# A change to a kernel

A Trainium2 kernel in raw Bass. Each change is traced through the code before it is run; then its result is given, and at the end why.

## The inputs

The reference program's inputs, by name, type and shape:

~~~text
x: float32 [4, 512, 512]
ctx_1024: float32 [4, 512, 256]
L0_xattn_in_proj_w: float32 [512, 256]
L0_xattn_conv_w: float32 [512, 4]
L0_xattn_conv_b: float32 [512]
L0_xattn_x_proj_w: float32 [48, 512]
L0_xattn_dt_proj_w: float32 [512, 16]
L0_xattn_dt_proj_b: float32 [512]
L0_xattn_A_log: float32 [512, 16]
L0_xattn_D: float32 [512]
L0_ffn_wa: float32 [512, 16]
L0_ffn_rg: float32 [16, 512, 256]
L0_ffn_rgb: float32 [16, 256]
L0_ffn_rw1: float32 [16, 512, 256]
L0_ffn_rb1: float32 [16, 256]
L0_ffn_rw2: float32 [16, 256, 512]
L0_ffn_rb2: float32 [16, 512]
L0_ffn_sg: float32 [2, 512, 256]
L0_ffn_sgb: float32 [2, 256]
L0_ffn_sw1: float32 [2, 512, 256]
L0_ffn_sb1: float32 [2, 256]
L0_ffn_sw2: float32 [2, 256, 512]
L0_ffn_sb2: float32 [2, 512]
~~~

## The kernel

This version passes the check below. Parts that the changes do not touch are left out, as marked.

~~~python
from contextlib import ExitStack
import concourse.bass as bass
from concourse import mybir
F32 = mybir.dt.float32
F32R = mybir.dt.float32r
I32 = mybir.dt.int32
U32 = mybir.dt.uint32
ALU = mybir.AluOpType
ACT = mybir.ActivationFunctionType
AX_X = mybir.AxisListType.X
P = 128
BANK = 512
B, L, D = 4, 512, 512
DM, DI, DS, DR, DC = 256, 512, 16, 16, 4
E, SH, F, TOPK = 16, 2, 256, 2
T = B * L
NT = T // P
LT = L // P
EC = DI // P
KC = D // P
MC = DM // P
FC = F // P
STEPS = B * DS
NBLK = (T * TOPK + E * (P - 1)) // P
SLOTS = 4
RING = 4
CROWS = 8
AHEAD = 3
GROUP = NT // 2
XD = DR + 2 * DS
EPS = 1e-5
def kernel_body(nc, x, ctx_t, in_proj_t, conv_w, conv_b, x_proj_t, dt_proj_t, dt_b,
                               a_log, d_skip, wa, r_up, r_b1, r_down, r_b2, s_up, s_bg, s_b1,
                               s_down, s_b2, out):
    xn_dram = nc.dram_tensor("xn_scratch", [T + P, D], F32, kind="Internal").ap()
    cm_dram = nc.dram_tensor("cm_rows", [B, DS, L], F32, kind="Internal").ap()
    with ExitStack() as ctx:
        def sb(name, shape, dt=F32):
            return ctx.enter_context(nc.sbuf_tensor(name, shape, dt))
        def sem(name):
            return ctx.enter_context(nc.semaphore(name))
        ps = ctx.enter_context(nc.psum_tensor("ps", [P, 8, BANK], F32))
        r0 = sb("r0", [P, 10240])
        with ExitStack() as first:
            mem = first.enter_context(nc.sbuf_tensor("mem", [P, 3 * EC * T], F32))
            acc = first.enter_context(nc.sbuf_tensor("acc", [P, NT, DI], F32))
        split = sb("split", [P, 3 * EC * T])
        acc_again = sb("acc_again", [P, NT * DI])
        ru, rd, rt = (mem[:, i * EC * T:(i + 1) * EC * T] for i in range(3))
        split_u, split_d, split_t = (split[:, i * EC * T:(i + 1) * EC * T] for i in range(3))
        def view(region, start, *shape):
            n = 1
            for s in shape:
                n *= s
            v = region[:, start:start + n]
            if len(shape) == 2:
                v = v.rearrange("p (a b) -> p a b", b=shape[1])
            if len(shape) == 3:
                v = v.rearrange("p (a b c) -> p a b c", b=shape[1], c=shape[2])
            return v
# ... lines 61 to 71 left out
        PROJ_BANK = (0, 1, 4, 5)
        DT_BANK = (6, 7)
        TURN_BANK = ((0, 1, 4, 5), (0, 1, 4, 5), (0, 1, 4, 5), (6, 7, 4, 5))
# ... lines 75 to 78 left out
        def on_pool(k):
            return range(EC) if k % 2 else range(EC - 1)
        def pool_units(k):
            return (EC - 1) * k + k // 2
        def vector_units(k):
            return (k + 1) // 2
        A_TILES = range(LT - 1)
        Y_BANK = 4
# ... lines 87 to 89 left out
        SIDE_BANK = (4, 5, 6, 7)
        x_head, x_rest = (tuple(view(split_u, (2 * i + part) * KC * L, KC, L) for i in range(2)) for part in range(2))
        UPS, DOWNS = SH * KC * 2 * F, SH * FC * D
        HALF = UPS // SH // 2
# ... lines 94 to 101 left out
        GATE_BANK = ((0, 1, 2, 3), SIDE_BANK, SIDE_BANK, SIDE_BANK)
        SPLIT_AT = {2 * DS + 8: 0, 2 * DS + 11: 1, 2 * DS + 14: 2, 3 * DS + 1: 3, 3 * DS + 8: 4, 3 * DS + 11: 5}
        def one_pass(ap):
            return ap.bitcast(F32R)
        UP = KC * 2 * F
        up_w = view(r0, 0, SLOTS, UP)
        xg = view(r0, 10240 - RING * D, RING, D)
        B1_AT = EC * T - E // 2 * D
        B2_AT = B1_AT + E * 2 * F
        LATE_AT = B2_AT + E * D
        down_w = view(mem, 0, SLOTS, FC * D).rearrange("p s (c d) -> p s c d", c=FC)
        b2_all = view(mem, B2_AT, E, D)
        xgt = view(split, LATE_AT, 2, D)
        hyt = view(mem, LATE_AT + 4 * D, 2, F)
        b1_all = view(mem, B1_AT, E, 2 * F)
        hb = view(mem, LATE_AT + 2 * D, 2, 2 * F)
        hg = view(mem, LATE_AT + 4 * D + 4 * F, 2, F)
        hy = view(mem, LATE_AT + 4 * D + 6 * F, 2, F)
        ident = sb("ident", [P, P])
        before = sb("before", [P, P])
        ones = sb("ones", [P, P])
        xproj_sb = sb("xproj_sb", [P, EC, XD])
# ... lines 124 to 165 left out
        with ExitStack() as listing:
            blk_val = listing.enter_context(nc.sbuf_tensor("blk_val", [P, 2, GROUP, 2 * NBLK], F32))
        blk_val_again = sb("blk_val_again", [P, 2 * GROUP * 2 * NBLK])
# ... lines 169 to 180 left out
        y_sb = (sg[:, 0], sg[:, 1], sb2_sb[:, 0], sb2_sb[:, 1])
# ... lines 182 to 185 left out
        blk_hot = blk_cmp[:].rearrange("p j e -> p (j e)")[:, 0:GROUP * NBLK].rearrange("p (g j) -> p g j", j=NBLK)
        blk_f = sb("blk_f", [P, NBLK])
        blk_e = sb("blk_e", [P, NBLK], I32)
        blk_new = sb("blk_new", [P, NBLK])
        blk_run = sb("blk_run", [P, NBLK])
        blk_load = sb("blk_load", [P, NBLK], I32)
        blk_slot = sb("blk_slot", [P, NBLK], I32)
        ids = sb("ids", [P, NBLK], U32)
        row_w = sb("row_w", [P, NBLK])
        up_head = view(acc_again, 0, 2, 2 * UP)[:, :, 0:UP]
        up_rest = view(acc_again, 0, 2, 2 * UP)[:, :, UP:2 * UP]
        xgt_rest = view(blk_val_again, 0, 2, D)
        names = """
        waits_passed loaded_first loaded_scan loaded_b1 loaded_b2 loaded_shared loaded_sup loaded_sdown
        ctx_0 ctx_1 ctx_2 ctx_3
        consts_zeroed consts_made dskip_made nega_made
        proj_ready conv_first conv_tap conv_done u_ready
        xd_ready xd_copied bc_ready bc_copied dt_ready relu_made abs_made exp_made onep_made lost_made
        ln_made relu_less delta_ready du_made dut_ready dut_copied_a dut_copied_v
        decay_zeroed decay_ready dbut_made_p dbut_made_a dbu_ready state_ready weighed_p weighed_v y_turned y_drained
        cm_stored cb_0 cb_1 cb_2 cb_3 cb_4 cb_5 cb_6 cb_7
# ... lines 207 to 218 left out
        S = {n: sem(n) for n in names}
        def tile(tensor, t):
            return tensor[:, bass.ds(t, 1)].rearrange("p o n -> p (o n)")
        def since(eng, semaphore, count):
            if not (isinstance(count, int) and count <= 0):
                eng.wait_ge(semaphore, count)
        def wait_apart(eng, semaphore, count):
            eng.wait_ge(semaphore, count)
            eng.sem_inc(S["waits_passed"], 1)
        def up_weights(slot_j):
            return up_w[:, bass.ds(slot_j, 1)].rearrange("p o n -> p (o n)")
        def down_weights(slot_j, fc):
            return down_w[:, bass.ds(slot_j, 1), fc].rearrange("p o d -> p (o d)")
        block = ctx.enter_context(nc.Block())
        ds = bass.ds
        @block.sync
        def _(sp):
            s = S
            sp.dma_start(inp_sb, in_proj_t).then_inc(s["loaded_first"], 16)
            sp.dma_start(convw_sb[:], conv_w).then_inc(s["loaded_first"], 16)
# ... lines 239 to 283 left out
            sp.wait_ge(s["xn_even_stored"], 16 * NT // 2)
            sp.wait_ge(s["xn_odd_stored"], 16 * NT // 2)
            def load(weights, r_weights, loaded, j, r):
                e = sp.value_load(blk_e[0:1, ds(j, 1)], min_val=0, max_val=E - 1)
                new = sp.value_load(blk_load[0:1, ds(j, 1)], min_val=0, max_val=1)
                slot_j = sp.value_load(blk_slot[0:1, ds(j, 1)], min_val=0, max_val=SLOTS - 1)
                sp.dma_start(weights[:, ds(slot_j, 1)], r_weights[ds(e, 1)].rearrange("e p n -> p e n"), cond=new).then_inc(s[f"{loaded}_{r}"], 16)
            def load_up(j, r):
                if not isinstance(j, int) or j >= SLOTS:
                    wait_apart(sp, s["upr_made"], j - SLOTS + 1)
                load(up_w, r_up, "up", j, r)
            def load_down(j, r):
                if not isinstance(j, int) or j >= SLOTS:
                    wait_apart(sp, s["o_ready"], j - SLOTS + 1)
                load(down_w, r_down, "down", j, r)
            for j in range(SLOTS):
                load_up(j, j)
            sp.wait_ge(s["sh_ready"], SH * FC * (B - 1))
            for j in range(SLOTS):
# ... lines 303 to 321 left out
        def _(pool):
# ... lines 323 to 342 left out
            pool.wait_ge(s["consts_made"], 8)
            pool.tensor_scalar(early_f[:], tok_f[:], float(T), 1.0, ALU.subtract, ALU.mult).then_inc(s["consts_made"], 1)
            pool.tensor_scalar(pad_f[:], tok_f[:, 0:1], float(T), 1.0, ALU.add, ALU.mult).then_inc(s["consts_made"], 1)
            pool.wait_ge(s["loaded_scan"], 16 * 5)
            for b in range(B):
                pool.wait_ge(s["u_ready"], EC * (b + 1))
                for ec in range(EC):
                    pool.tensor_scalar(d_u[:, b, ec], u[:, b, ec], dskip_sb[:, ec:ec + 1], 1.0,
                                       ALU.mult, ALU.mult).then_inc(s["dskip_made"], 1)
            def rstd_first(b):
                pool.wait_ge(s["ln1_var"], b + 1)
                since(pool, s["gate_ready"], EC * b)
                pool.tensor_tensor(rstd[:], var_eps[:], minus_half[:], ALU.pow).then_inc(s["ln1_rstd"], 1)
            rstd_first(0)
            pool.wait_ge(s["bc_copied"], B)
            def turned_product(k):
                t = (k // DS) * LT + LT - 1
                pool.wait_ge(s["dut_copied_v"], 2 * (k // DS + 1))
                if k < 2:
                    pool.wait_ge(s["dut_ready"], LT * (k + 1))
                since(pool, s["dbu_ready"], EC * (k - 1))
                pool.tensor_scalar(dbu_t[:, k % 2, LT - 1], du_t[:, t], bc[:, t, DR + k % DS:DR + k % DS + 1],
                                   1.0, ALU.mult, ALU.mult).then_inc(s["dbut_made_p"], 1)
            def weigh(k):
                pool.wait_ge(s[f"cb_{k % CROWS}"], 16 * (k // CROWS + 1))
                for ec in on_pool(k):
                    pool.wait_ge(s["state_ready"], EC * k + 2 * (ec // 2) + 2)
                    pool.tensor_tensor(state[:, k % 2, ec], state[:, k % 2, ec], cb[:, k % CROWS], ALU.mult).then_inc(
                        s["weighed_p"], 1)
            def rest(to, value, head, made):
                pool.tensor_tensor(one_pass(to), value, head, ALU.subtract).then_inc(s[made], 1)
            def weight_rests(c):
                pool.wait_ge(s["wh_made"], c + 1)
                if c < 4:
                    cols = slice(c * HALF, (c + 1) * HALF)
                    rest(sup_rest_all[:, cols], sup_raw[:, cols], sup_head_all[:, cols], "wr_made")
                else:
                    cols = slice((c - 4) * HALF, (c - 3) * HALF)
                    rest(sdown_rest_all[:, cols], sdown_raw[:, cols], sdown_head_all[:, cols], "wr_made")
# ... lines 382 to 395 left out
            def rstd_second(b):
                pool.wait_ge(s["ln2_var"], b + 1)
                pool.tensor_tensor(rstd2[:], var_eps2[:], minus_half[:], ALU.pow).then_inc(s["ln2_rstd"], 1)
            def base(b):
                for lt in range(LT):
                    t = b * LT + lt
                    pool.wait_ge(s["xn_ready"], t + 1)
                    pool.tensor_tensor(acc[:, t], acc[:, t], xn[b % 2][:, lt], ALU.add).then_inc(s["base_xn"], 1)
                    pool.wait_ge(s["base_xn"], t + 1)
                    pool.tensor_tensor(acc[:, t], acc[:, t], sb2_sb[:, 0], ALU.add).then_inc(s["base_ready"], 1)
# ... lines 406 to 416 left out
            def store_base(t):
                pool.wait_ge(s["so_added"], t + 1)
                pool.dma_start(out[t * P:(t + 1) * P, :], acc[:, t]).then_inc(s["early_stored" if t < NT // 2 else "late_stored"], 16)
            for t in range(NT - LT):
                store_base(t)
# ... lines 422 to 425 left out
            def fetch(j):
                pool.indirect_dma_start(out=xg[:, j % RING], out_offset=None, in_=xn_dram,
                                        in_offset=bass.IndirectOffsetOnAxis(ids[:, j:j + 1], 0)).then_inc(
                                            s[f"xg_{j % RING}"], 16)
            for j in range(RING):
# ... lines 431 to 434 left out
            pool.wait_ge(s["early_stored"], 16 * NT // 2)
            pool.wait_ge(s["late_stored"], 16 * NT // 2)
            BEHIND = 4
            for i in range(NBLK + BEHIND):
                if i + RING < NBLK:
                    pool.wait_ge(s["xgt_ready"], i + 1)
                    fetch(i + RING)
                j = i - BEHIND
                if j < 0:
                    continue
                pool.wait_ge(s["yb_ready"], j + 1)
                pool.tensor_scalar(y_sb[j % RING], y_sb[j % RING], row_w[:, j:j + 1], 1.0, ALU.mult, ALU.mult).then_inc(
                    s["y_ready"], 1)
                if j >= 2:
                    pool.wait_ge(s["y_odd" if j % 2 else "y_even"], 16 * (j // 2))
                if 0 < j < 3:
                    pool.wait_ge(s["y_even" if j % 2 else "y_odd"], 16)
                elif j >= 3:
                    landed = pool.value_load(blk_wait[0:1, j:j + 1], min_val=16, max_val=16 * NBLK)
                    wait_apart(pool, s["y_even" if j % 2 else "y_odd"], landed)
                wait_apart(pool, s["y_ready"], j + 1)
                pool.indirect_dma_start(out=out, out_offset=bass.IndirectOffsetOnAxis(ids[:, j:j + 1], 0),
                                        in_=y_sb[j % RING], in_offset=None, compute_op=ALU.add).then_inc(
                                            s["y_odd" if j % 2 else "y_even"], 16)
            pool.wait_ge(s["y_even"], 16 * ((NBLK + 1) // 2))
            pool.wait_ge(s["y_odd"], 16 * (NBLK // 2))
        @block.scalar
        def _(act):
            s = S
            act.preload_act_table(ACT.Silu)
            act.wait_ge(s["loaded_first"], 16 * 3)
            def last_tap(i):
                act.wait_ge(s["proj_ready"], i + 1)
                since(act, s["u_ready"], i - 3)
                act.activation(conv[:, i % 4], ps[:, PROJ_BANK[i % 4]], ACT.Identity, bias=convb_sb[:, i % EC:i % EC + 1],
                               scale=convw_sb[:, i % EC, DC - 1:DC]).then_inc(s["conv_first"], 1)
            def silu(i):
                b, ec = i // EC, i % EC
                act.wait_ge(s["conv_done"], i + 1)
                act.activation(u[:, b, ec], conv[:, i % 4], ACT.Silu).then_inc(s["u_ready"], 1)
            def copy_x_dbl(b):
                act.wait_ge(s["xd_ready"], b + 1)
                act.copy(x_dbl[0:XD, b], ps[0:XD, 2]).then_inc(s["xd_copied"], 1)
            def copy_bc(b):
                act.wait_ge(s["bc_ready"], b + 1)
                act.copy(bc[:, b * LT:(b + 1) * LT].rearrange("p t c -> p (t c)"),
                         ps[:, 3, 0:LT * XD]).then_inc(s["bc_copied"], 1)
            def copies(b, part):
                if part == 1:
                    copy_x_dbl(b)
                if part == 2:
                    copy_bc(b)
            def magnitudes(b, ecs):
                for ec in ecs:
                    act.wait_ge(s["dt_ready"], b * EC + ec + 1)
                    act.activation(e_abs[:, b % 2, ec], ps[:, DT_BANK[ec % 2]], ACT.Abs,
                                   bias=dtb_sb[:, ec:ec + 1]).then_inc(s["abs_made"], 1)
                    act.activation(delta[:, b, ec], ps[:, DT_BANK[ec % 2]], ACT.Relu,
                                   bias=dtb_sb[:, ec:ec + 1]).then_inc(s["relu_made"], 1)
# ... lines 494 to 511 left out
            def exponential(b):
                act.wait_ge(s["abs_made"], EC * (b + 1))
                act.activation(e_abs[:, b % 2], e_abs[:, b % 2], ACT.Exp, scale=-1.0).then_inc(s["exp_made"], 1)
            def logarithm(b):
                act.wait_ge(s["lost_made"], b + 1)
                act.activation(one_e[:, b % 2], one_e[:, b % 2], ACT.Ln).then_inc(s["ln_made"], 1)
            def copy_du(b):
                for lt in range(0, LT, 2):
                    t = b * LT + lt
                    act.wait_ge(s["dut_ready"], t + 1)
                    act.copy(du_t[:, t], ps[:, TURN_BANK[b][lt]]).then_inc(s["dut_copied_a"], 1)
            exponential(0)
            copies(1, 2)
# ... lines 525 to 544 left out
            def decays(k):
                b, n = k // DS, k % DS
                act.wait_ge(s["delta_ready"], b + 1)
                if k < 2:
                    act.wait_ge(s["relu_less"], k + 3)
                for ec in range(EC):
                    since(act, s["state_ready"], EC * (k - 2) + ec + 1)
                    act.activation(decay[:, k % 2, ec, 1:L], delta[:, b, ec, 1:L], ACT.Exp,
                                   scale=nega[:, ec, n:n + 1]).then_inc(s["decay_ready"], 1)
            def turned_products(k):
                act.wait_ge(s["dut_copied_v"], 2 * (k // DS + 1))
                act.wait_ge(s["dut_copied_a"], 2 * (k // DS + 1))
                if k < 2:
                    act.wait_ge(s["dut_ready"], LT * (k + 1))
                since(act, s["dbu_ready"], EC * (k - 1))
                for lt in A_TILES:
                    t = (k // DS) * LT + lt
                    act.activation(dbu_t[:, k % 2, lt], du_t[:, t], ACT.Copy,
                                   scale=bc[:, t, DR + k % DS:DR + k % DS + 1]).then_inc(s["dbut_made_a"], 1)
            def drain(b):
                act.wait_ge(s["y_turned"], EC * DS * (b + 1))
                for lt in range(LT):
                    act.copy(acc[:, b * LT + lt], ps[:, Y_BANK + lt]).then_inc(s["y_drained"], 1)
            def weight_heads(c):
                if c < 4:
                    act.wait_ge(s["loaded_sup"], 16)
                    cols = slice(c * HALF, (c + 1) * HALF)
                    act.copy(one_pass(sup_head_all[:, cols]), sup_raw[:, cols]).then_inc(s["wh_made"], 1)
                else:
                    act.wait_ge(s["loaded_sdown"], 16)
                    cols = slice((c - 4) * HALF, (c - 3) * HALF)
                    act.copy(one_pass(sdown_head_all[:, cols]), sdown_raw[:, cols]).then_inc(s["wh_made"], 1)
            turned_products(0)
            decays(0)
# ... lines 579 to 581 left out
            for k in range(1, STEPS):
# ... lines 583 to 587 left out
                if k == 2 * DS:
                    act.wait_ge(s["loaded_shared"], 16 * 4)
                    act.copy(one_pass(wa_head[:]), wa_raw[:]).then_inc(s["wah_made"], 1)
                if k in SPLIT_AT:
                    weight_heads(SPLIT_AT[k])
            def gates(b):
                act.wait_ge(s["ln1_ready"], b + 1)
                if b == 0:
                    act.wait_ge(s["decay_ready"], EC * STEPS)
                since(act, s["gt_ready"], LT * b)
                for ec in range(EC):
                    act.activation(gates_of[b][:, ec], xb[b % 2][:, ec], ACT.Silu, bias=shift[:, ec:ec + 1],
                                   scale=rstd[:, ec:ec + 1]).then_inc(s["gate_ready"], 1)
            def turn_normed(b):
                for lt in range(LT):
                    t = b * LT + lt
                    act.wait_ge(s["xnt_ready"], t + 1)
                    if b >= 2:
                        act.wait_ge(s["sh_ready"], SH * FC * (b - 1))
                        act.wait_ge(s["scores_ready"], b - 1)
                    act.copy(one_pass(x_head[b % 2][:, :, lt * P:(lt + 1) * P]), ps[:, SIDE_BANK[lt]].rearrange(
                        "p (k n) -> p k n", n=P)).then_inc(s["xnt_copied"], 1)
            def gelu(i):
                q = i % (SH * FC)
                act.wait_ge(s["sh_ready"], i + 1)
                since(act, s["sy_ready"], i - 1)
                act.activation(sg[:, i % 2], ps[:, 2 * (i % 2)], ACT.Gelu,
                               bias=sbg_sb[:, q // FC, q % FC:q % FC + 1]).then_inc(s["sg_ready"], 1)
            def hidden_heads(i):
                q = i % (SH * FC)
                act.wait_ge(s["sy_ready"], i + 1)
                act.copy(one_pass(sy_head[:, q]), sy_raw[:, q]).then_inc(s["syh_made"], 1)
            def copy_scores(b):
                act.wait_ge(s["scores_ready"], b + 1)
                since(act, s["logits_ready"], LT * (b - 1))
                act.copy(scores[b % 2], ps[0:E, SIDE_BANK[1]]).then_inc(s["scores_copied"], 1)
            def copy_logits(first, last):
                act.wait_ge(s["logits_ready"], LT * (last + 1))
                act.copy(aff[:, first * LT:(last + 1) * LT].rearrange("p t e -> p (t e)"),
                         ps[:, SIDE_BANK[0], first * LT * E:(last + 1) * LT * E]).then_inc(s["logits_copied"], 1)
            act.preload_act_table(ACT.Silu)
            gates(0)
# ... lines 630 to 665 left out
            hidden_heads(9)
            for i in range(10, 16):
                gelu(i)
                if i > 10:
                    hidden_heads(i - 1)
            hidden_heads(15)
            def turn_tokens(j, half):
                act.wait_ge(s["xgt_ready"], j + 1)
                since(act, s["h_ready"], j - 1)
                act.copy(one_pass(xgt[:, half]), ps[:, 4 + half]).then_inc(s["xgt_copied"], 1)
            def weight_head(j, r, round_):
                slot_j = act.value_load(blk_slot[0:1, ds(j, 1)], min_val=0, max_val=SLOTS - 1)
                act.wait_ge(s[f"up_{r}"], 16 * (round_ + 1))
                since(act, s["h_ready"], j - 1)
                act.copy(one_pass(up_head[:, r % 2]), up_weights(slot_j)).then_inc(s["uph_made"], 1)
            def hidden_gate(j, half):
                act.wait_ge(s["hb_ready"], j + 1)
                act.activation(hg[:, half], hb[:, half, 0:F], ACT.Gelu).then_inc(s["hg_ready"], 1)
            def turn_hidden(j, half):
                act.wait_ge(s["hyt_ready"], j + 1)
                since(act, s["o_ready"], j - 1)
                act.copy(hyt[:, half], ps[:, 2 + half, 0:F]).then_inc(s["hyt_copied"], 1)
            def step(j, round_, r):
                if not isinstance(j, int) or j + 2 < NBLK:
                    weight_head(j + 2, (r + 2) % RING, round_ + (r + 2) // RING)
                    turn_tokens(j + 2, r % 2)
                hidden_gate(j, r % 2)
                turn_hidden(j, r % 2)
            act.wait_ge(s["blocks_ready"], 3)
            act.wait_ge(s["early_stored"], 16 * NT // 2)
            weight_head(0, 0, 0)
            act.wait_ge(s["so_ready"], NT)
            turn_tokens(0, 0)
            turn_tokens(1, 1)
            act.wait_ge(s["late_stored"], 16 * NT // 2)
            weight_head(1, 1, 0)
            for j in range(RING):
                step(j, 0, j)
            with act.Fori(1, (NBLK - 2) // RING) as jj:
                for r in range(RING):
                    step(RING * jj + r, jj, r)
            for j in range((NBLK - 2) // RING * RING, NBLK):
                step(j, j // RING, j % RING)
        @block.vector
        def _(dve):
            s = S
            for i in range(NT):
                dve.wait_ge(s["conv_first"], i + 1)
                c, ec = conv[:, i % 4], i % EC
                for back in range(1, DC):
                    if back > 1:
                        dve.wait_ge(s["conv_tap"], (DC - 2) * i + back - 1)
                    dve.scalar_tensor_tensor(
                        out=c[:, back:L], in0=ps[:, PROJ_BANK[i % 4], 0:L - back],
                        scalar=convw_sb[:, ec, DC - 1 - back:DC - back], in1=c[:, back:L],
                        op0=ALU.mult, op1=ALU.add).then_inc(s["conv_done" if back == DC - 1 else "conv_tap"], 1)
            def one_and_lost(b):
                e_b, one_b = e_abs[:, b % 2], one_e[:, b % 2]
                dve.wait_ge(s["exp_made"], b + 1)
                since(dve, s["delta_ready"], b - 1)
                dve.tensor_scalar(one_b, e_b, 1.0, None, ALU.add).then_inc(s["onep_made"], 1)
                dve.wait_ge(s["onep_made"], b + 1)
                dve.scalar_tensor_tensor(out=e_b, in0=one_b, scalar=-1.0, in1=e_b, op0=ALU.add,
                                         op1=ALU.subtract).then_inc(s["lost_made"], 1)
            def less_lost(b):
                dve.wait_ge(s["lost_made"], b + 1)
                dve.wait_ge(s["relu_made"], EC * (b + 1))
                dve.tensor_tensor(delta[:, b], delta[:, b], e_abs[:, b % 2], ALU.subtract).then_inc(s["relu_less"], 1)
            def add_logarithm(b):
                d = delta[:, b]
                dve.wait_ge(s["ln_made"], b + 1)
                dve.wait_ge(s["relu_less"], b + 1)
                dve.tensor_tensor(d, one_e[:, b % 2], d, ALU.add).then_inc(s["delta_ready"], 1)
            def delta_u(b):
                dve.wait_ge(s["delta_ready"], b + 1)
                dve.wait_ge(s["xd_ready"], b + 1)
                dve.wait_ge(s["dskip_made"], EC * (b + 1))
                dve.tensor_tensor(u[:, b], delta[:, b], u[:, b], ALU.mult).then_inc(s["du_made"], 1)
            def first_norm(b):
                dve.wait_ge(s["x_odd" if b % 2 else "x_even"], 16 * (b // 2 + 1))
# ... lines 746 to 754 left out
                dve.scalar_tensor_tensor(out=shift[:], in0=meanvar[:, :, 0], scalar=-1.0, in1=rstd[:],
                                         op0=ALU.mult, op1=ALU.mult).then_inc(s["ln1_ready"], 1)
            def copy_du(b):
                for lt in range(1, LT, 2):
                    t = b * LT + lt
                    dve.wait_ge(s["dut_ready"], t + 1)
                    dve.tensor_copy(du_t[:, t], ps[:, TURN_BANK[b][lt]]).then_inc(s["dut_copied_v"], 1)
# ... lines 762 to 781 left out
            for half in range(2):
                dve.memset(decay[:, half, :, 0:1], 0.0).then_inc(s["decay_zeroed"], 1)
            dve.wait_ge(s["decay_zeroed"], 2)
            dve.wait_ge(s["cm_stored"], 16 * B)
            def scans(k):
                half = k % 2
                for ec in range(0, EC, 2):
                    since(dve, s["y_turned"], EC * (k - 2) + ec + 2)
                    dve.wait_ge(s["decay_ready"], EC * k + ec + 2)
                    dve.wait_ge(s["dbu_ready"], EC * k + ec + 2)
                    dve.tensor_tensor_scan(state[:, half, ec:ec + 2].rearrange("p e l -> p (e l)"),
                                           decay[:, half, ec:ec + 2].rearrange("p e l -> p (e l)"),
                                           ps[:, ec:ec + 2].rearrange("p e l -> p (e l)"), 0.0, ALU.mult,
                                           ALU.add).then_inc(s["state_ready"], 2)
            def weigh(k):
                dve.wait_ge(s[f"cb_{k % CROWS}"], 16 * (k // CROWS + 1))
                dve.wait_ge(s["state_ready"], EC * (k + 1))
                dve.tensor_tensor(state[:, k % 2, EC - 1], state[:, k % 2, EC - 1], cb[:, k % CROWS], ALU.mult).then_inc(
                    s["weighed_v"], 1)
            scans(0)
# ... lines 802 to 832 left out
            def token_rests(b):
                for lt in range(LT):
                    t = b * LT + lt
                    dve.wait_ge(s["xnt_copied"], t + 1)
                    cols = slice(lt * P, (lt + 1) * P)
                    dve.tensor_tensor(one_pass(x_rest[b % 2][:, :, cols]), ps[:, SIDE_BANK[lt]].rearrange("p (k n) -> p k n", n=P),
                                      x_head[b % 2][:, :, cols], ALU.subtract).then_inc(s["xr_made"], 1)
            def hidden_rests(i):
                q = i % (SH * FC)
                dve.wait_ge(s["syh_made"], i + 1)
                dve.tensor_tensor(one_pass(sy_rest[:, q]), sy_raw[:, q], sy_head[:, q], ALU.subtract).then_inc(s["syr_made"], 1)
            def hidden_shared(i):
                q = i % (SH * FC)
                dve.wait_ge(s["sg_ready"], i + 1)
                since(dve, s["so_ready"], LT * (i // (SH * FC)))
                dve.scalar_tensor_tensor(out=sy_raw[:, q], in0=ps[:, 2 * (i % 2) + 1],
                                         scalar=sb1_sb[:, q // FC, q % FC:q % FC + 1], in1=sg[:, i % 2],
                                         op0=ALU.add, op1=ALU.mult).then_inc(s["sy_ready"], 1)
            def add_shared(b, tiles):
                for lt in tiles:
                    t = b * LT + lt
                    dve.wait_ge(s["so_ready"], t + 1)
                    dve.wait_ge(s["base_ready"], t + 1)
                    dve.tensor_tensor(acc[:, t], ps[:, 6 + lt % 2], acc[:, t], ALU.add).then_inc(s["so_added"], 1)
# ... lines 857 to 873 left out
            def weigh_pairs():
                dve.tensor_tensor(wsum[:], top[:, :, 0], top[:, :, 1], ALU.add).then_inc(s["wsum_made"], 1)
                dve.wait_ge(s["wsum_made"], 1)
                dve.reciprocal(wsum[:], wsum[:]).then_inc(s["wsum_made"], 1)
                dve.wait_ge(s["wsum_made"], 2)
                for k in range(TOPK):
                    dve.tensor_tensor(weight[:, k], top[:, :, k], wsum[:], ALU.mult).then_inc(s["weights_ready"], 1)
# ... lines 881 to 914 left out
            def spread_pairs(g):
# ... lines 916 to 927 left out
                for o, value in enumerate((slot_id, weight)):
                    dve.tensor_tensor(blk_val[:, g % 2, :, o * NBLK:(o + 1) * NBLK], blk_hot,
                                      value[:, k, tiles].unsqueeze(2).to_broadcast([P, GROUP, NBLK]),
                                      ALU.mult).then_inc(s["blkval_made"], 1)
            def list_ids():
                dve.wait_ge(s["ids_listed"], 1)
                dve.tensor_scalar(ids[:], ps[:, SIDE_BANK[0], 0:NBLK], pad_f[:, 0:1], None, ALU.add).then_inc(s["ids_ready"], 1)
                dve.tensor_copy(row_w[:], ps[:, SIDE_BANK[0], NBLK:2 * NBLK]).then_inc(s["ids_ready"], 1)
            def list_blocks():
                dve.wait_ge(s["blkval_made"], 2 * 2 * TOPK)
# ... lines 938 to 951 left out
                dve.scalar_tensor_tensor(out=blk_wait[:], in0=blk_bar[:], scalar=16.0, in1=half_f[:, 1:NBLK + 1],
                                         op0=ALU.mult, op1=ALU.add).then_inc(s["blocks_ready"], 1)
                dve.tensor_tensor_scan(blk_run[:], ones[:, 0:NBLK], blk_new[:], -1.0, ALU.mult, ALU.add).then_inc(s["run_made"], 1)
                dve.wait_ge(s["run_made"], 1)
                rounds = (E - 1) // SLOTS
# ... lines 957 to 962 left out
                dve.scalar_tensor_tensor(out=blk_slot[:], in0=blk_f[:], scalar=-float(SLOTS), in1=blk_run[:],
                                         op0=ALU.mult, op1=ALU.add).then_inc(s["blocks_ready"], 1)
            every, early, late = range(LT), range(LT // 2), range(LT // 2, LT)
            gate_and_add(0, every)
# ... lines 967 to 1021 left out
            for i in range(12, 16):
                hidden_shared(i)
                hidden_rests(i)
            dve.wait_ge(s["blocks_ready"], 3)
            def expert_of(j):
                return dve.value_load(blk_e[0:1, ds(j, 1)], min_val=0, max_val=E - 1)
            def weight_rest(j, half):
                slot_j = dve.value_load(blk_slot[0:1, ds(j, 1)], min_val=0, max_val=SLOTS - 1)
                dve.wait_ge(s["uph_made"], j + 1)
                dve.tensor_tensor(one_pass(up_rest[:, half]), up_weights(slot_j), up_head[:, half],
                                  ALU.subtract).then_inc(s["upr_made"], 1)
            def token_rest(j, half):
                dve.wait_ge(s["xgt_copied"], j + 1)
                dve.tensor_tensor(one_pass(xgt_rest[:, half]), ps[:, 4 + half], xgt[:, half],
                                  ALU.subtract).then_inc(s["xgr_made"], 1)
            def hidden_bias(j, half):
                e = expert_of(j)
                dve.wait_ge(s["h_ready"], j + 1)
                since(dve, s["hg_ready"], j - 1)
                since(dve, s["hy_ready"], j - 1)
                dve.tensor_tensor(hb[:, half], ps[:, half], tile(b1_all, e), ALU.add).then_inc(s["hb_ready"], 1)
            def hidden(j, half):
                since(dve, s["hyt_ready"], j - 1)
                dve.wait_ge(s["hg_ready"], j + 1)
                dve.wait_ge(s["hb_ready"], j + 1)
                dve.tensor_tensor(hy[:, half], hg[:, half], hb[:, half, F:2 * F], ALU.mult).then_inc(s["hy_ready"], 1)
            def add_bias(j, r, round_):
                e = expert_of(j)
                if not isinstance(j, int) or j >= RING:
                    wait_apart(dve, s["y_odd" if r % 2 else "y_even"], 16 * (RING // 2 * round_ + r // 2 - 1))
                dve.wait_ge(s["o_ready"], j + 1)
                dve.tensor_tensor(y_sb[r], ps[:, 6 + r % 2], tile(b2_all, e), ALU.add).then_inc(s["yb_ready"], 1)
            def step(j, round_, r):
                hidden_bias(j, r % 2)
                if not isinstance(j, int) or 0 < j < NBLK - 1:
                    token_rest(j + 1, (r + 1) % 2)
                if not isinstance(j, int) or j >= 2:
                    add_bias(j - 2, (r - 2) % RING, round_ + (r - 2) // RING)
                hidden(j, r % 2)
                if not isinstance(j, int) or j + 2 < NBLK:
                    weight_rest(j + 2, r % 2)
            weight_rest(0, 0)
            add_shared(3, every)
            token_rest(0, 0)
            token_rest(1, 1)
            weight_rest(1, 1)
            for j in range(2 * RING):
                if j == 0:
                    dve.wait_ge(s["loaded_b1"], 16 * 2)
                if j == 2:
                    dve.wait_ge(s["loaded_b2"], 16 * 2)
                step(j, j // RING, j % RING)
            with dve.Fori(2, (NBLK - 2) // RING) as jj:
                for r in range(RING):
                    step(RING * jj + r, jj, r)
# ... lines 1077 to 1081 left out
        def _(pe):
            s = S
            def project_in(b):
                pe.wait_ge(s[f"ctx_{b}"], 16)
                for ec in range(EC):
                    i = b * EC + ec
                    since(pe, s["conv_done"], i - 3)
                    for mc in range(MC):
                        mm = pe.matmul(ps[:, PROJ_BANK[i % 4]], inp_sb[:, mc, ec * P:(ec + 1) * P],
                                       ctx_sb[:, mc, b * L:(b + 1) * L], start=(mc == 0), stop=(mc == MC - 1))
                    mm.then_inc(s["proj_ready"], 1)
            def project_x(b):
                pe.wait_ge(s["u_ready"], EC * (b + 1))
                since(pe, s["xd_copied"], b)
                for ec in range(EC):
                    mm = pe.matmul(ps[0:XD, 2], xproj_sb[:, ec, :], u[:, b, ec],
                                   start=(ec == 0), stop=(ec == EC - 1))
                mm.then_inc(s["xd_ready"], 1)
            def turn_bc(b):
                pe.wait_ge(s["xd_copied"], b + 1)
                since(pe, s["bc_copied"], b)
                for i in range(LT):
                    mm = pe.transpose(ps[:, 3, i * XD:(i + 1) * XD], x_dbl[0:XD, b, i * P:(i + 1) * P], ident[0:XD, 0:XD])
                mm.then_inc(s["bc_ready"], 1)
            def project_dt(b):
                pe.wait_ge(s["xd_copied"], b + 1)
                for ec in range(EC):
                    since(pe, s["relu_made"], EC * b + ec - 1)
                    pe.matmul(ps[:, DT_BANK[ec % 2]], dtproj_sb[:, ec * P:(ec + 1) * P], x_dbl[0:DR, b],
                              start=True, stop=True).then_inc(s["dt_ready"], 1)
            def turn_du(b):
                pe.wait_ge(s["du_made"], b + 1)
                if b == B - 1:
                    pe.wait_ge(s["relu_made"], EC * B)
                for lt in range(LT):
                    t = b * LT + lt
                    since(pe, s["dut_copied_v" if lt % 2 else "dut_copied_a"], 2 * (b - 1) + lt // 2 + 1)
                    for ec in range(EC):
                        mm = pe.transpose(ps[:, TURN_BANK[b][lt], ec * P:(ec + 1) * P], u[:, b, ec, lt * P:(lt + 1) * P], ident[:])
                    mm.then_inc(s["dut_ready"], 1)
# ... lines 1122 to 1145 left out
            def products(k, ecs):
                pe.wait_ge(s["dbut_made_p"], k + 1)
                pe.wait_ge(s["dbut_made_a"], len(A_TILES) * (k + 1))
                for ec in ecs:
                    since(pe, s["state_ready"], EC * (k - 1) + ec + 1)
                    for lt in range(LT):
                        mm = pe.transpose(ps[:, ec, lt * P:(lt + 1) * P], dbu_t[:, k % 2, lt, ec * P:(ec + 1) * P], ident[:])
                    mm.then_inc(s["dbu_ready"], 1)
            def seed(b):
                pe.wait_ge(s["dskip_made"], EC * (b + 1))
                if b == 0:
                    pe.wait_ge(s["dut_copied_a"], NT // 2)
                    pe.wait_ge(s["dut_copied_v"], NT // 2)
                for lt in range(LT):
                    since(pe, s["y_drained"], LT * (b - 1) + lt + 1)
                    for ec in range(EC):
                        pe.matmul(ps[:, Y_BANK + lt, ec * P:(ec + 1) * P], d_u[:, b, ec, lt * P:(lt + 1) * P], ident[:],
                                  is_transpose=True, start=(ec == 0), stop=False)
# ... lines 1164 to 1216 left out
            def split_product(to, operands, first=True, last=True):
                n = len(operands)
                for i, (l_head, l_rest, r_head, r_rest) in enumerate(operands):
                    pe.matmul(to, one_pass(l_head), one_pass(r_head), start=(first and i == 0), stop=False)
                    pe.matmul(to, one_pass(l_head), one_pass(r_rest), start=False, stop=False)
                    mm = pe.matmul(to, one_pass(l_rest), one_pass(r_head), start=False,
                                   stop=(last and i == n - 1))
                return mm
            def logits(b):
                pe.wait_ge(s["xr_made"], LT * (b + 1))
                if b + 1 < B:
                    pe.wait_ge(s["gated"], LT * (b + 2))
                split_product(ps[0:E, SIDE_BANK[1]],
                              [(wa_head[:, kc], wa_rest[:, kc], x_head[b % 2][:, kc], x_rest[b % 2][:, kc])
                               for kc in range(KC)]).then_inc(s["scores_ready"], 1)
            def turn_logits(b):
                pe.wait_ge(s["scores_copied"], b + 1)
                if b == 2:
                    pe.wait_ge(s["xr_made"], LT * B)
                for lt in range(LT):
                    t = b * LT + lt
                    pe.transpose(ps[:, SIDE_BANK[0], t * E:(t + 1) * E], scores[b % 2][:, lt * P:(lt + 1) * P],
                                 ident[0:E, 0:E]).then_inc(s["logits_ready"], 1)
# ... lines 1240 to 1267 left out
            def count_and_rank():
                pe.wait_ge(s["member_made"], 1)
                for t in range(NT):
                    mm = pe.matmul(ps[:, SIDE_BANK[0], 0:E], one_pass(ones[:]), one_pass(member[:, t]), start=(t == 0), stop=(t == NT - 1))
                mm.then_inc(s["count_ready"], 1)
                pe.matmul(ps[:, SIDE_BANK[1], 0:NT * E], one_pass(before[:]), one_pass(member[:].rearrange("p t e -> p (t e)")), start=True, stop=False)
                for t in range(NT - 1):
                    mm = pe.matmul(ps[:, SIDE_BANK[1], (t + 1) * E:NT * E], one_pass(ones[:]),
                                   one_pass(member[:, t:t + 1]).to_broadcast([P, NT - 1 - t, E]), start=False, stop=(t == NT - 2))
                mm.then_inc(s["rank_ready"], 1)
            def list_pairs(g):
                pe.wait_ge(s["rowhot_made"], g + 1)
                pe.wait_ge(s["blkval_made"], 2 * (g + 1))
                if g == 0:
                    pe.wait_ge(s["cnt_made"], 1)
                for i in range(GROUP):
                    mm = pe.matmul(ps[:, SIDE_BANK[0], 0:2 * NBLK], row_hot[:, g % 2, i], blk_val[:, g % 2, i],
                                   start=(g == 0 and i == 0), stop=(g == 2 * TOPK - 1 and i == GROUP - 1))
                mm.then_inc(s["ids_listed" if g == 2 * TOPK - 1 else "group_listed"], 1)
# ... lines 1287 to 1328 left out
            up_shared(15)
            down_shared(3)
            pe.wait_ge(s["blocks_ready"], 3)
            pe.wait_ge(s["sy_ready"], SH * FC * B)
            pe.wait_ge(s["ids_ready"], 2)
            pe.wait_ge(s["so_added"], NT)
            def turn_tokens(j, r, round_):
                pe.wait_ge(s[f"xg_{r}"], 16 * (round_ + 1))
                since(pe, s["xgr_made"], j - 1)
                for kc in range(KC):
                    mm = pe.transpose(ps[:, 4 + r % 2, kc * P:(kc + 1) * P], xg[:, r, kc * P:(kc + 1) * P], ident[:])
                mm.then_inc(s["xgt_ready"], 1)
            def up(j, r):
                pe.wait_ge(s["xgr_made"], j + 1)
                pe.wait_ge(s["upr_made"], j + 1)
                since(pe, s["hb_ready"], j - 1)
                split_product(ps[:, r % 2], [(xgt[:, r % 2, kc * P:(kc + 1) * P], xgt_rest[:, r % 2, kc * P:(kc + 1) * P],
                                              up_head[:, r % 2, kc * 2 * F:(kc + 1) * 2 * F],
                                              up_rest[:, r % 2, kc * 2 * F:(kc + 1) * 2 * F])
                                             for kc in range(KC)]).then_inc(s["h_ready"], 1)
            def turn_hidden(j, r):
                pe.wait_ge(s["hy_ready"], j + 1)
                since(pe, s["hyt_copied"], j - 1)
                for fc in range(FC):
                    mm = pe.transpose(ps[:, 2 + r % 2, fc * P:(fc + 1) * P], hy[:, r % 2, fc * P:(fc + 1) * P], ident[:])
                mm.then_inc(s["hyt_ready"], 1)
            def down(j, r, round_):
                slot_j = pe.value_load(blk_slot[0:1, ds(j, 1)], min_val=0, max_val=SLOTS - 1)
                pe.wait_ge(s["hyt_copied"], j + 1)
                pe.wait_ge(s[f"down_{r}"], 16 * (round_ + 1))
                since(pe, s["yb_ready"], j - 1)
                for fc in range(FC):
                    mm = pe.matmul(ps[:, 6 + r % 2], hyt[:, r % 2, fc * P:(fc + 1) * P], down_weights(slot_j, fc),
                                   start=(fc == 0), stop=(fc == FC - 1))
                mm.then_inc(s["o_ready"], 1)
            def step(j, round_, r):
                up(j + 1, (r + 1) % RING)
                turn_hidden(j, r)
                if not isinstance(j, int) or j + 3 < NBLK:
                    turn_tokens(j + 3, (r + 3) % RING, round_ + (r + 3) // RING)
                if not isinstance(j, int) or j >= 1:
                    down(j - 1, (r - 1) % RING, round_ + (r - 1) // RING)
# ... lines 1371 to 1388 left out
def _columns(v, n):
    return v.reshape(n, P).T
def _rows(w, n):
    import numpy as np
    w = w.reshape(*w.shape[:-2], n, P, w.shape[-1])
    return np.swapaxes(w, -3, -2)
def kernel(**inputs):
# ... lines 1396 to 1423 left out
    for name, a in laid.items():
        a = np.ascontiguousarray(a)
        arrays[f"in_{name}"] = a
        args.append(nc.dram_tensor(f"in_{name}", a.shape, mybir.dt.from_np(a.dtype), kind="ExternalInput").ap())
    out = nc.dram_tensor("out", [T + P, D], F32, kind="ExternalOutput").ap()
# ... lines 1429 to 1432 left out
~~~

## The check

Each version is built for the chip and then run in the instruction-level simulator with its race detector on. The run must end, and the outputs must be finite and agree with the reference within bounds. A version can fail by a data race, a semaphore race, a deadlock, NaN or inf, wrong values, a read of memory that it has not written, or a refusal by the build. The simulator fills memory that was never written with NaN and refuses most reads of bytes that still belong to an earlier tile.

## Change 1, to the kernel above

~~~diff
--- before.py
+++ after.py
@@ -26,6 +26,7 @@
 RING = 4
 CROWS = 8
 AHEAD = 3
+KSPLIT = 2
 GROUP = NT // 2
 XD = DR + 2 * DS
 EPS = 1e-5
@@ -111,7 +112,7 @@
         LATE_AT = B2_AT + E * D
         down_w = view(mem, 0, SLOTS, FC * D).rearrange("p s (c d) -> p s c d", c=FC)
         b2_all = view(mem, B2_AT, E, D)
-        xgt = view(split, LATE_AT, 2, D)
+        xgt = view(mem, LATE_AT, 2, D)
         hyt = view(mem, LATE_AT + 4 * D, 2, F)
         b1_all = view(mem, B1_AT, E, 2 * F)
         hb = view(mem, LATE_AT + 2 * D, 2, 2 * F)
@@ -192,9 +193,11 @@
         blk_slot = sb("blk_slot", [P, NBLK], I32)
         ids = sb("ids", [P, NBLK], U32)
         row_w = sb("row_w", [P, NBLK])
-        up_head = view(acc_again, 0, 2, 2 * UP)[:, :, 0:UP]
-        up_rest = view(acc_again, 0, 2, 2 * UP)[:, :, UP:2 * UP]
-        xgt_rest = view(blk_val_again, 0, 2, D)
+        UPS_SPLIT = KSPLIT * 2 * F
+        up_head = view(acc_again, 0, 2, UPS_SPLIT)
+        up_rest = view(acc_again, 2 * UPS_SPLIT, 2, UPS_SPLIT)
+        xgt_head = view(blk_val_again, 0, 2, KSPLIT * P)
+        xgt_rest = view(blk_val_again, 2 * KSPLIT * P, 2, KSPLIT * P)
         names = """
         waits_passed loaded_first loaded_scan loaded_b1 loaded_b2 loaded_shared loaded_sup loaded_sdown
         ctx_0 ctx_1 ctx_2 ctx_3
@@ -225,8 +228,8 @@
         def wait_apart(eng, semaphore, count):
             eng.wait_ge(semaphore, count)
             eng.sem_inc(S["waits_passed"], 1)
-        def up_weights(slot_j):
-            return up_w[:, bass.ds(slot_j, 1)].rearrange("p o n -> p (o n)")
+        def up_weights(slot_j, first, last):
+            return up_w[:, bass.ds(slot_j, 1), first * 2 * F:last * 2 * F].rearrange("p o n -> p (o n)")
         def down_weights(slot_j, fc):
             return down_w[:, bass.ds(slot_j, 1), fc].rearrange("p o d -> p (o d)")
         block = ctx.enter_context(nc.Block())
@@ -290,7 +293,7 @@
                 sp.dma_start(weights[:, ds(slot_j, 1)], r_weights[ds(e, 1)].rearrange("e p n -> p e n"), cond=new).then_inc(s[f"{loaded}_{r}"], 16)
             def load_up(j, r):
                 if not isinstance(j, int) or j >= SLOTS:
-                    wait_apart(sp, s["upr_made"], j - SLOTS + 1)
+                    wait_apart(sp, s["h_ready"], j - SLOTS + 1)
                 load(up_w, r_up, "up", j, r)
             def load_down(j, r):
                 if not isinstance(j, int) or j >= SLOTS:
@@ -442,9 +445,7 @@
                 j = i - BEHIND
                 if j < 0:
                     continue
-                pool.wait_ge(s["yb_ready"], j + 1)
-                pool.tensor_scalar(y_sb[j % RING], y_sb[j % RING], row_w[:, j:j + 1], 1.0, ALU.mult, ALU.mult).then_inc(
-                    s["y_ready"], 1)
+                pool.wait_ge(s["y_ready"], j + 1)
                 if j >= 2:
                     pool.wait_ge(s["y_odd" if j % 2 else "y_even"], 16 * (j // 2))
                 if 0 < j < 3:
@@ -452,7 +453,6 @@
                 elif j >= 3:
                     landed = pool.value_load(blk_wait[0:1, j:j + 1], min_val=16, max_val=16 * NBLK)
                     wait_apart(pool, s["y_even" if j % 2 else "y_odd"], landed)
-                wait_apart(pool, s["y_ready"], j + 1)
                 pool.indirect_dma_start(out=out, out_offset=bass.IndirectOffsetOnAxis(ids[:, j:j + 1], 0),
                                         in_=y_sb[j % RING], in_offset=None, compute_op=ALU.add).then_inc(
                                             s["y_odd" if j % 2 else "y_even"], 16)
@@ -672,12 +672,13 @@
             def turn_tokens(j, half):
                 act.wait_ge(s["xgt_ready"], j + 1)
                 since(act, s["h_ready"], j - 1)
-                act.copy(one_pass(xgt[:, half]), ps[:, 4 + half]).then_inc(s["xgt_copied"], 1)
+                act.copy(one_pass(xgt_head[:, half]), ps[:, 4 + half, 0:KSPLIT * P]).then_inc(s["xgt_copied"], 1)
+                act.copy(xgt[:, half, KSPLIT * P:D], ps[:, 4 + half, KSPLIT * P:D]).then_inc(s["xgt_copied"], 1)
             def weight_head(j, r, round_):
                 slot_j = act.value_load(blk_slot[0:1, ds(j, 1)], min_val=0, max_val=SLOTS - 1)
                 act.wait_ge(s[f"up_{r}"], 16 * (round_ + 1))
                 since(act, s["h_ready"], j - 1)
-                act.copy(one_pass(up_head[:, r % 2]), up_weights(slot_j)).then_inc(s["uph_made"], 1)
+                act.copy(one_pass(up_head[:, r % 2]), up_weights(slot_j, 0, KSPLIT)).then_inc(s["uph_made"], 1)
             def hidden_gate(j, half):
                 act.wait_ge(s["hb_ready"], j + 1)
                 act.activation(hg[:, half], hb[:, half, 0:F], ACT.Gelu).then_inc(s["hg_ready"], 1)
@@ -685,20 +686,24 @@
                 act.wait_ge(s["hyt_ready"], j + 1)
                 since(act, s["o_ready"], j - 1)
                 act.copy(hyt[:, half], ps[:, 2 + half, 0:F]).then_inc(s["hyt_copied"], 1)
+            def block_result(j, r):
+                act.wait_ge(s["yb_ready"], j + 1)
+                act.activation(y_sb[r], y_sb[r], ACT.Copy, scale=row_w[:, ds(j, 1)]).then_inc(s["y_ready"], 1)
             def step(j, round_, r):
                 if not isinstance(j, int) or j + 2 < NBLK:
                     weight_head(j + 2, (r + 2) % RING, round_ + (r + 2) // RING)
                     turn_tokens(j + 2, r % 2)
                 hidden_gate(j, r % 2)
+                if not isinstance(j, int) or j >= 2:
+                    block_result(j - 2, (r - 2) % RING)
                 turn_hidden(j, r % 2)
             act.wait_ge(s["blocks_ready"], 3)
             act.wait_ge(s["early_stored"], 16 * NT // 2)
             weight_head(0, 0, 0)
+            weight_head(1, 1, 0)
             act.wait_ge(s["so_ready"], NT)
             turn_tokens(0, 0)
             turn_tokens(1, 1)
-            act.wait_ge(s["late_stored"], 16 * NT // 2)
-            weight_head(1, 1, 0)
             for j in range(RING):
                 step(j, 0, j)
             with act.Fori(1, (NBLK - 2) // RING) as jj:
@@ -706,6 +711,8 @@
                     step(RING * jj + r, jj, r)
             for j in range((NBLK - 2) // RING * RING, NBLK):
                 step(j, j // RING, j % RING)
+            for j in range(NBLK - 2, NBLK):
+                block_result(j, j % RING)
         @block.vector
         def _(dve):
             s = S
@@ -1028,11 +1035,11 @@
             def weight_rest(j, half):
                 slot_j = dve.value_load(blk_slot[0:1, ds(j, 1)], min_val=0, max_val=SLOTS - 1)
                 dve.wait_ge(s["uph_made"], j + 1)
-                dve.tensor_tensor(one_pass(up_rest[:, half]), up_weights(slot_j), up_head[:, half],
+                dve.tensor_tensor(one_pass(up_rest[:, half]), up_weights(slot_j, 0, KSPLIT), up_head[:, half],
                                   ALU.subtract).then_inc(s["upr_made"], 1)
             def token_rest(j, half):
-                dve.wait_ge(s["xgt_copied"], j + 1)
-                dve.tensor_tensor(one_pass(xgt_rest[:, half]), ps[:, 4 + half], xgt[:, half],
+                dve.wait_ge(s["xgt_copied"], 2 * (j + 1))
+                dve.tensor_tensor(one_pass(xgt_rest[:, half]), ps[:, 4 + half, 0:KSPLIT * P], xgt_head[:, half],
                                   ALU.subtract).then_inc(s["xgr_made"], 1)
             def hidden_bias(j, half):
                 e = expert_of(j)
@@ -1061,10 +1068,10 @@
                 if not isinstance(j, int) or j + 2 < NBLK:
                     weight_rest(j + 2, r % 2)
             weight_rest(0, 0)
+            weight_rest(1, 1)
             add_shared(3, every)
             token_rest(0, 0)
             token_rest(1, 1)
-            weight_rest(1, 1)
             for j in range(2 * RING):
                 if j == 0:
                     dve.wait_ge(s["loaded_b1"], 16 * 2)
@@ -1335,17 +1342,24 @@
             def turn_tokens(j, r, round_):
                 pe.wait_ge(s[f"xg_{r}"], 16 * (round_ + 1))
                 since(pe, s["xgr_made"], j - 1)
+                since(pe, s["xgt_copied"], 2 * (j - 1))
                 for kc in range(KC):
                     mm = pe.transpose(ps[:, 4 + r % 2, kc * P:(kc + 1) * P], xg[:, r, kc * P:(kc + 1) * P], ident[:])
                 mm.then_inc(s["xgt_ready"], 1)
             def up(j, r):
+                slot_j = pe.value_load(blk_slot[0:1, ds(j, 1)], min_val=0, max_val=SLOTS - 1)
+                pe.wait_ge(s["xgt_copied"], 2 * (j + 1))
                 pe.wait_ge(s["xgr_made"], j + 1)
                 pe.wait_ge(s["upr_made"], j + 1)
                 since(pe, s["hb_ready"], j - 1)
-                split_product(ps[:, r % 2], [(xgt[:, r % 2, kc * P:(kc + 1) * P], xgt_rest[:, r % 2, kc * P:(kc + 1) * P],
+                split_product(ps[:, r % 2], [(xgt_head[:, r % 2, kc * P:(kc + 1) * P], xgt_rest[:, r % 2, kc * P:(kc + 1) * P],
                                               up_head[:, r % 2, kc * 2 * F:(kc + 1) * 2 * F],
                                               up_rest[:, r % 2, kc * 2 * F:(kc + 1) * 2 * F])
-                                             for kc in range(KC)]).then_inc(s["h_ready"], 1)
+                                             for kc in range(KSPLIT)], last=False)
+                for kc in range(KSPLIT, KC):
+                    mm = pe.matmul(ps[:, r % 2], xgt[:, r % 2, kc * P:(kc + 1) * P], up_weights(slot_j, kc, kc + 1),
+                                   start=False, stop=(kc == KC - 1))
+                mm.then_inc(s["h_ready"], 1)
             def turn_hidden(j, r):
                 pe.wait_ge(s["hy_ready"], j + 1)
                 since(pe, s["hyt_copied"], j - 1)
~~~

### Trace

1. The diff, in order.
   - `KSPLIT = 2` is added.
   - `xgt` is viewed on `mem` instead of `split`, with the same offset.
   - `up_head` and `up_rest` shrink to 2 × 1024 floats each in `acc_again`. `xgt_head` and `xgt_rest` are 2 × 256 floats each in `blk_val_again`.
   - `up_weights` takes a chunk range.
   - `load_up` waits on `h_ready` instead of `upr_made`.
   - Pool loses its `tensor_scalar`, its `yb_ready` wait and the apart wait on `y_ready`. It now waits on `y_ready` first.
   - ACT `turn_tokens` makes two copies (`xgt_copied` +2). `weight_head` is halved, `block_result` is added, `weight_head(1)` moves earlier and the `late_stored` wait goes.
   - DVE `weight_rest` and `token_rest` are halved, and `weight_rest(1, 1)` moves before `add_shared(3)`.
   - PE `turn_tokens` gains an `xgt_copied` wait. `up` gains a `value_load`, a wait, and two fp32 matmuls after the split ones.

2. Sizes. UP = 4·512 = 2048 and UPS_SPLIT = 2·512 = 1024. `up_head` covers floats 0..2048 of `acc_again` and `up_rest` 2048..4096, out of 8192. NBLK = 6128 // 128 = 47, so `blk_val_again` has 2·8·94 = 1504 floats. `xgt_head` takes 0..512 and `xgt_rest` 512..1024. B1_AT = 4096, B2_AT = 12288 and LATE_AT = 20480. `xgt` covers 20480..21504 and `hb` starts at 21504. `mem` and `split` have equal shapes and start from the same freed place, so the bytes are those of before. No allocation grows.

3. Does dropping `late_stored` expose a base tile that is still being stored? Tiles 0..7 of `acc` are floats 0..4096 and tiles 8..15 are 4096..8192. All four split buffers end at 4096. ACT still has `act.wait_ge(s["early_stored"], 16 * NT // 2)` = 128, all eight stores, before its first write. DVE's `up_rest` write follows `uph_made`. The dropped wait guarded floats 4096.. that nothing now writes.

4. Moved weight work. DVE `weight_rest(1, 1)` needs `uph_made` 2. ACT's `weight_head(1, 1, 0)` needs only `blocks_ready` ≥ 3, `up_1` ≥ 16 and `early_stored`, and sits before `so_ready` ≥ 16. So PE may need `add_shared(3)` to free banks 6 and 7 without closing a cycle: DVE is held by ACT, and ACT is not held by PE. `down_shared` is partly left out, but `weight_rest(0, 0)` already stood at that point behind the same `early_stored`.

5. `xgt_head` is now written by ACT over old `blk_val` bytes. Last reader: PE `list_pairs`. PE passes `ids_ready` 2 before `turn_tokens`, and ACT waits `xgt_ready` ≥ 1. This gives PE reads, then `xgt_ready`, then the ACT write.

6. Counts of `xgt_copied`. Block j brings it to 2(j+1). `token_rest(j)` waits 2(j+1): 2 for j=0, 4 for j=1, 94 for j=46. DVE therefore reads bank 4+half only after both ACT reads of that bank. PE `turn_tokens(j)` waits `xgr_made` j−1 and `xgt_copied` 2(j−1). For j=2 these are 1 and 2, so both readers of block 0 are done before bank 4 is rewritten. No two engines meet in the bank.

7. Reuse of halves. ACT writes `xgt`, `xgt_head` and `up_head` for j after `h_ready` ≥ j−1, which means `up(j-2)` is complete. The last fp32 matmul now raises `h_ready`, and the Trainium skill says that matmuls complete in program order, so it covers the split ones too. DVE's rests follow ACT's copies. Both `xgt` columns 256..512 are written by the second copy, and PE reads exactly kc = 2, 3. Columns 0..256 of `xgt` are neither written nor read.

8. PE's direct read of `up_w`. Is the load done, and can it be overwritten? `up(j)` waits `upr_made` j+1, behind `uph_made`, behind `up_r`. A block with `new` = 0 uses an earlier load whose semaphore ACT has already passed. `load_up(j)` waits `h_ready` ≥ j−3, so `up(j-4)` is done. The run four back has no block later than j−4. With the old `upr_made` wait PE's new read would have been open; the changed line closes it. `blk_slot` is ready for PE's `value_load` through `blocks_ready` ≥ 3.

9. Does `h_ready` in `load_up` stall the chain? ACT step j needs load j+2, which needs `up(j-2)`, issued in PE step j−3. The SP loop is left out, but an up load k placed before down load k' would stall only if k−5 were beyond step k'+1. Nothing printed suggests such a distance.

10. Operands of the new matmuls. `up_w[:, ds, 1024:1536]` with "p o n -> p (o n)" has the same form as `down_w[:, ds, fc]`, a partial row with o of 1. The stationary is [128,128] fp32 and the moving operand [128,512] fp32, with output in one bank; `down` uses the same widths. The group starts once (kc=0 head) and all later matmuls use `start=False`, so the bits stay set and sums add. Values buffered for the `one_pass` matmuls of `up` are all written through `one_pass`; the plain `xgt` now lives under `mem`, beside `hyt`, which is also plain.

11. Numbers. Chunks 0 and 1 keep three products; chunks 2 and 3 use unrounded fp32 operands. `up_head` offset kc·512 for kc<2 matches `up_weights(slot, 0, 2)`. Precision does not fall by a visible amount.

12. `block_result`. In step 2 it handles block 0, slot 0; at j=4 block 2, (0−2)%4 = 2; at j=46 block 44; the tail handles 45 and 46, slots 1 and 2. Total 47, matching Pool's last `y_ready` 47. It reads what DVE wrote after `yb_ready` ≥ j+1. `row_w` is ordered through `ids_ready` 2 on PE, `o_ready`, DVE and `yb_ready`. Pool waits `y_ready` before the scatter, and `add_bias(j+4)` still waits for that scatter. Pool's other waits remain.

13. Cycle check in ACT step j. `block_result(j-2)` needs `add_bias(j-2)` in DVE step j. That follows `hidden_bias(j)` and `token_rest(j+1)`, the latter needing ACT step j−1. It needs `down(j-2)` in PE step j−1, which needs `hyt_copied` j−1 from ACT step j−2. It also needs scatter j−6, hence `block_result(j-6)` from ACT step j−4. Pool before that scatter needs `xgt_ready` j−1, PE step j−5. Every need points backwards. DVE `hidden(j)` needs `hg_ready`, issued before `block_result` on ACT.

14. Is `scale=row_w[:, ds(j, 1)]` legal with a register offset? `turned_products` uses ACT.Copy with a [P,1] scale at a static place; dynamic tensor operands occur on ACT (`up_weights`). The Trainium skill allows scale as a per-partition pointer but does not say whether its address may come from a register. No printed line shows a refusal, and this remains the only open point.

15. Weighing. The riskiest new access is PE's read of `up_w`, closed by `wait_apart(sp, s["h_ready"], j - SLOTS + 1)`. Bank 4/5 sharing is closed by the doubled counts. The residual doubt is the build's view of the register-addressed scale. The forecast is a pass.

Verdict before the run: it passes the check (chance of passing: 80 in 100).

### Result

The version passed the check. It also gave the right result on a Trainium2 chip.

## Why change 1 passed

A near version failed with a data race:

~~~text
PsumBankConflict: PSUM bank conflict (core 0): DVE READ(ps) and the earlier Activation READ(ps) both use PSUM bank 4, partitions 0-31, and nothing orders them: the earlier instruction is Activation instruction #637 and engine DVE is only synchronized with Activation instructions through #636.
Prior Instruction I-4567 : ACT TensorCopy out=[dt.float32@mem_set+20736:[[24576, 128], [1, 256]]] in=[dt.float32@ps_set+2304:[[4096, 128], [1, 256]]]  update:S[xgt_copied]++1
[cut]
~~~

From that version to this one:

~~~diff
--- before.py
+++ after.py
@@ -1039,5 +1039,5 @@
                                   ALU.subtract).then_inc(s["upr_made"], 1)
             def token_rest(j, half):
-                dve.wait_ge(s["xgt_copied"], 2 * j + 1)
+                dve.wait_ge(s["xgt_copied"], 2 * (j + 1))
                 dve.tensor_tensor(one_pass(xgt_rest[:, half]), ps[:, 4 + half, 0:KSPLIT * P], xgt_head[:, half],
                                   ALU.subtract).then_inc(s["xgr_made"], 1)
~~~

The easiest place to break was PSUM bank 4 (and bank 5), because `turn_tokens` on ACT now makes two copies out of it, each raising `xgt_copied` by 1. DVE's `token_rest` reads `ps[:, 4 + half, 0:KSPLIT * P]` from the same bank. Its `dve.wait_ge(s["xgt_copied"], 2 * (j + 1))` waits for both copies: 2 at j=0, 4 at j=1, 94 at j=46.

The near version waited for `2 * j + 1`, which the first copy alone meets (1 at j=0). The message names the second copy. Its source `ps_set+2304` is 4·512 + 256, columns 256 onward of bank 4. Its target `mem_set+20736` is 20480 + 256, which is `xgt[:, 0, KSPLIT * P:D]`. DVE was synchronized only through #636, while this copy is #637. The columns are disjoint and both accesses are reads, yet the conflict counts by bank and partitions.

That rule comes from the message. The Trainium skill's PSUM page agrees: a ScalarE read beside a VectorE read on one bank and quadrant raises `PSUM_COLLISION`, also at disjoint columns. The near version on a chip is not run.

On PE, `since(pe, s["xgt_copied"], 2 * (j - 1))` and the `xgr_made` wait keep the next transpose out of the bank until its readers finish.

The trace in hindsight. The forecast was right. Step 6 decided it: its counts 2, 4 and 94 recount correctly, and it states that DVE reads the bank only after both ACT reads, which is exactly what the near version lacked. Recounted among others: 47 blocks, `LATE_AT` 20480, `h_ready` at j−3 in `load_up`, and tail slots 1 and 2.

Step 9 rested on the left-out SP loop, and step 4 partly on the unprinted parts of `down_shared`; the pass shows no hang in either place in that run. Step 14 left open whether ACT takes `scale=row_w[:, ds(j, 1)]` with a register address; the build and the correct chip result settle that it does. Step 11's claim on precision is borne out by the check.

To carry over. When one PSUM read that raises a semaphore is split into two, recount every wait on that semaphore so that another engine enters the bank only after the last of them. Disjoint columns, or both accesses being reads, do not excuse the wait.
